# A change to a kernel

A Trainium2 kernel in raw Bass. Each change is traced through the code before it is run; then its result is given, and at the end why.

## The inputs

From the reference program:

~~~python
kernel_name = 'mk_seq_preln_d1_jaxref_r8_7ce3b1'
~~~

The reference program's inputs, by name, type and shape:

~~~text
L0_attn_x: float32 [4, 1024, 128]
L0_attn_Wqkv: float32 [128, 384]
L0_attn_Wout: float32 [128, 128]
L0_ffn_group_centroids: float32 [8, 128]
L0_ffn_expert_centroids: float32 [32, 128]
L0_ffn_bias: float32 [32]
L0_ffn_wg: float32 [32, 128, 256]
L0_ffn_wu: float32 [32, 128, 256]
L0_ffn_wd: float32 [32, 256, 128]
L0_ffn_sg: float32 [128, 256]
L0_ffn_su: float32 [128, 256]
L0_ffn_sd: float32 [256, 128]
~~~

## The kernel

This version passes the check below. Parts that the changes do not touch are left out, as marked.

~~~python
from collections import namedtuple
from contextlib import ExitStack
import concourse.bass as bass
from concourse import mybir
F32 = mybir.dt.float32
F32R = mybir.dt.float32r
BF16 = mybir.dt.bfloat16
U32 = mybir.dt.uint32
ALU = mybir.AluOpType
ACT = mybir.ActivationFunctionType
AX = mybir.AxisListType
P = 128
H, DH, WIN = 16, 8, 64
HALF = DH // 2
STRIP = 64
NS = P // STRIP
NG = H // NS
NPART = 6
Q_SLOTS = ((0, 1, 3), (3, 1, 2), (5, 1, 1))
K_SLOTS = ((1, 2, 3), (0, 4, 2), (2, 1, 1))
PEN_ROW = NPART * DH
PW = 2 * P
NX = 4
NU = PW // P * H // 4
NEG = -1e30
NE, NGR, TOPG, TOPK = 32, 8, 4, 4
EPG = NE // NGR
FF = 256
EPS = 1e-5
Tile = namedtuple("Tile", "n half b")
def tile_of(half, b):
    return Tile(2 * half + b, half, b)
def constants(N, T):
    import numpy as np
# ... lines 35 to 45 left out
    fields = {
# ... lines 47 to 53 left out
        "numbers": np.tile(np.arange(NE), (P, 1)),
        "first": np.tile(np.arange(NE) * (cap // P), (P, 1)),
        "limit": np.tile((np.arange(NE) + 1) * cap, (P, 1)),
# ... lines 57 to 60 left out
    at, where = 0, {}
    for name, a in fields.items():
        where[name] = (at, a.shape[1])
        at += a.shape[1]
    return np.concatenate([np.asarray(a, np.float32) for a in fields.values()], 1), where, cap
def block_kernel(nc, x, w_qkv, w_out, group_c, expert_c, bias, w_g, w_u, w_d, s_g, s_u, s_d, const, out, where, cap):
    BT, T, D = x.shape
    N = BT * T
    NT = N // P
    NP = N // PW
    NSLOT = NE * cap
    ST = cap // P
    ROW = D + 2
    OOB = float(1 << 20)
    QK_SCALE = float(DH) ** -0.5
    CH = cap // 2
    TAB = where["cos"][0]
    NM = N // 512
    DRAIN = 4
    EARLY = 6
    NR = 16
    CSTEPS = 2
    GROUPS = ((0, 2), (2, 4), (4, 12), (12, 20), (20, 28), (28, 32))
    def group_of(n):
        return [g for g, (first, last) in enumerate(GROUPS) if first <= 2 * n < last][0]
    NB = 3
    NZERO = 8
    FILL_ROWS = (0, 64, 112, P)
    NFILL = 4
    assert all(n * ST >= PW * k for k, n in enumerate(FILL_ROWS[:3])) and cap <= 3 * PW
    assert D == P and cap % P == 0 and NT % 2 == 0 and H * DH == D and T % PW == 0 and T // PW == NX
    x_v = x.rearrange("b (t p) d -> p (b t) d", p=P)
    out_v = out.rearrange("b (t p) d -> p (b t) d", p=P)
    slots_d = nc.dram_tensor("expert_slots", [NSLOT, ROW], F32, kind="Internal").ap()
    pairs_d = nc.dram_tensor("pair_results", [N * TOPK, D], F32, kind="Internal").ap()
    q_d = nc.dram_tensor("rotated_queries", [NP, NPART, DH, NS, NG * PW], BF16, kind="Internal").ap()
    k_d = nc.dram_tensor("rotated_keys", [NP, NPART, DH, NS, NG * (WIN + PW)], BF16, kind="Internal").ap()
    slots_v = slots_d.rearrange("(e p j) c -> e p (j c)", p=P, j=ST)
    pairs_v = pairs_d.rearrange("(p t k) d -> t p (k d)", p=P, k=TOPK)
    with ExitStack() as ctx:
        def sb(name, shape, dt=F32, stack=None):
            return (stack or ctx).enter_context(nc.sbuf_tensor(name, shape, dt))
        def sem(name):
            return ctx.enter_context(nc.semaphore(name))
        bank_pairs = [ctx.enter_context(nc.psum_tensor(f"banks{i}", [P, 2, 512], F32)) for i in range(4)]
        bank = [bank_pairs[i // 2][:, i % 2] for i in range(8)]
# ... lines 107 to 110 left out
        def field(name):
            at, n = where[name]
            return cst[:, at:at + n]
        ident = field("ident")
        numbers = field("numbers")
# ... lines 116 to 184 left out
        wgu = sb("wgu", [P, 2, 2, FF])
        wdn = sb("wdn", [P, 2, 2, D])
        fill = sb("fill", [P, ST, ROW])
        zero = sb("zero", [P, TOPK * D])
        xg = sb("xg", [P, 2, ST, ROW])
        ypair = sb("ypair", [P, 2, ST, 2])
        yidx = sb("yidx", [P, 2, ST], U32)
        with ExitStack() as attention_only:
            qS = sb("qS", [P, NX, NG, PW], BF16, attention_only)
# ... lines 194 to 197 left out
        xgT_parts = sb("xgT_parts", [P, 2, 2, cap], F32R)
        hact = sb("hact", [P, 2, 2, cap])
        sact = sb("sact", [P, 2, 2, 512])
        yout = sb("yout", [P, 2, ST, D])
        rload = sb("rload", [P, NR, TOPK, D])
        results = [rload[:, 2 * c:2 * c + 2] for c in range(NR // 2)]
# ... lines 204 to 209 left out
        pos_read slots slot_ready sh_gu sh_act sh_mul sh_down sh_added
        xgT_done xgT_hi xgT_lo wgu_hi wgu_lo gu_done h_act h_mul down_done y_evac ypair_ready yidx_ready half_sum comb_step stored""".split()
        S = namedtuple("Semaphores", names)(*[sem(n) for n in names])
        strips = [sem(f"strips{b}") for b in range(NX)]
        filled = [sem(f"filled{b}") for b in range(len(FILL_ROWS) - 1)]
        dispatched = [sem(f"dispatched{b}") for b in range(NB)]
        wgu_arrived = [sem(f"wgu_arrived{b}") for b in range(2)]
        wdn_arrived = [sem(f"wdn_arrived{b}") for b in range(2)]
        xg_arrived = [sem(f"xg_arrived{b}") for b in range(2)]
        y_sent = [sem(f"y_sent{b}") for b in range(2)]
        r_arrived = [sem(f"r_arrived{b}") for b in range(NR // 2)]
        def wait(eng, s, value):
            if not (isinstance(value, int) and value < 1):
                eng.wait_ge(s, value)
        def hold(eng):
            eng.nop(nofuse=True)
        def attention_steps(step):
            for tau in range(-1, NP + 6):
                step(*[tau - k if 0 <= tau - k < NP else None for k in (-1, 0, 2, 3, 4, 5, 6)])
        def lagged_steps(eng, step, count, ahead):
            FIRST = 3
            LAST = FIRST + (count - 1 - FIRST) // 2 * 2
            lags = range(-1 if ahead else 0, 2)
            def straight(n):
                step(*[tile_of((n - k) // 2, (n - k) % 2) if 0 <= n - k < count else None for k in lags])
            for n in range(-1 if ahead else 0, FIRST):
                straight(n)
            with eng.Fori(0, (LAST - FIRST) // 2) as i:
                for c in range(2):
                    step(*[tile_of(i + (FIRST + c - k) // 2, (FIRST + c - k) % 2) for k in lags])
            for n in range(LAST, count + 1):
                straight(n)
        block = ctx.enter_context(nc.Block())
        @block.sync
        def _(sp):
# ... lines 245 to 251 left out
            def load_wgu(e, c):
                sp.dma_start(wgu[:, c, 0], w_g[e]).then_inc(wgu_arrived[c], 16)
                sp.dma_start(wgu[:, c, 1], w_u[e]).then_inc(wgu_arrived[c], 16)
            def load_wdn(e, c):
                sp.dma_start(wdn[:, c], w_d[e].rearrange("(h p) n -> p h n", p=P)).then_inc(wdn_arrived[c], 16)
            def load_slots(e, c):
                sp.dma_start(xg[:, c].rearrange("p j c -> p (j c)"), slots_v[e]).then_inc(xg_arrived[c], 16)
            def zero_pairs():
                per = NT // NZERO
                for i in range(NZERO):
                    sp.dma_start(pairs_d.rearrange("(p t k) d -> p t (k d)", p=P, k=TOPK)[:, i * per:(i + 1) * per],
                                 zero[:, :].unsqueeze(1).broadcast_to([P, per, TOPK * D])).then_inc(S.zeroed, 16)
            def fill_slots(part, first, last):
                per = NE // NFILL
                lo, hi = FILL_ROWS[part:part + 2]
                for i in range(first, last):
                    sp.dma_start(slots_v[i * per:(i + 1) * per, lo:hi].rearrange("e p c -> p e c"),
                                 fill[lo:hi, :, :].rearrange("p j c -> p (j c)").unsqueeze(1)
                                 .broadcast_to([hi - lo, per, ST * ROW])).then_inc(filled[part], 16)
            def write_part(m, a):
                for w, (to, (first, step, count), lead) in enumerate(((q_d, Q_SLOTS[a], WIN), (k_d, K_SLOTS[a], 0))):
                    if w and a == 0:
                        sp.wait_ge(S.key_lead, m + 1)
                    rows = to[m, first:first + step * (count - 1) + 1:step].rearrange("n d s (g t) -> (d s g) n t", g=NG)
                    sp.dma_start(rows, parts[:, m % 2, a, w, lead:].unsqueeze(1)
                                 .broadcast_to([P, count, WIN + PW - lead])).then_inc(S.qk_written, 16)
# ... lines 278 to 307 left out
            zero_pairs()
            for b in range(NB):
                sp.wait_ge(dispatched[b], 16 * 2 * TOPK * len(range(b, NP, NB)))
            for e in range(2):
                load_slots(e, e)
            def reload(e, c):
                sp.wait_ge(S.xgT_done, 2 * (e - 1))
                sp.wait_ge(S.ypair_ready, e - 1)
                load_slots(e, c)
                sp.wait_ge(S.wgu_lo, e - 1)
                load_wgu(e, c)
            def reload_down(e, c):
                sp.wait_ge(S.down_done, e - 1)
                load_wdn(e, c)
            reload(2, 0)
            with sp.Fori(0, (NE - 4) // 2) as i:
                for k in (3, 4):
                    reload(2 * i + k, k % 2)
                    reload_down(2 * i + (k - 1), (k - 1) % 2)
            reload(NE - 1, 1)
            reload_down(NE - 2, 0)
            reload_down(NE - 1, 1)
            for b in range(2):
                sp.wait_ge(y_sent[b], 16 * ST * (NE // 2))
            sp.wait_ge(S.zeroed, 16 * NZERO)
            pairs_in = pairs_d.rearrange("(p t k) d -> p t (k d)", p=P, k=TOPK)
            def load_results(q):
                c = q % (NR // 2)
                sp.dma_start(results[c].rearrange("p t k d -> p (t k d)"),
                             pairs_in[:, 2 * q:2 * q + 2, :].rearrange("p t c -> p (t c)")).then_inc(r_arrived[c], 16)
# ... lines 338 to 343 left out
        def _(pool):
# ... lines 345 to 353 left out
            def first_power(group):
                first, last = GROUPS[group]
                pool.wait_ge(S.ve1_ready, group + 1)
                pool.wait_ge(S.cent_len, 1)
                g.tensor_tensor(pn[:, first:last], ve1[:, first:last], mhalf[:, 0:last - first], ALU.pow).then_inc(S.n_pow, 1)
            first_power(0)
            first_power(1)
# ... lines 361 to 370 left out
            def step(n, f, p, s, w, r, z):
                y = z - 1 if z is not None and 0 < z and z - 1 + 4 < NP else None
                def dispatch(m, j, k):
                    g.indirect_dma_start(
                        out=slots_d, out_offset=bass.IndirectOffsetOnAxis(ap=sidx[:, m % NB, j, k:k + 1], axis=0),
                        in_=xfe[:, m % NB, j, k, :], in_offset=None, bounds_check=NSLOT - 1,
                        oob_is_err=False).then_inc(dispatched[m % NB], 16)
                def paced(maxima_done):
                    if p is not None:
                        pool.wait_ge(S.p1_reduced, NU * p + maxima_done)
                        hold(pool)
# ... lines 382 to 385 left out
                def marked():
                    pool.wait_ge(S.route, 16 * r + 16)
                    wait(pool, S.pos_done, r)
                    if r == 0:
                        pool.wait_ge(S.casts, 6)
                    g.tensor_tensor(oh2[:, :, :, :], oh[:, :, 0:2], oh[:, :, 2:TOPK], ALU.add).then_inc(S.marks_added, 1)
                    pool.wait_ge(S.marks_added, 2 * r + 1)
                    m = marks[:, r % 2]
                    g.tensor_tensor(m[:, 1:3], oh2[:, :, 0], oh2[:, :, 1], ALU.add).then_inc(S.sel_ready, 1)
                    pool.wait_ge(S.sel_ready, r + 1)
                    wait(pool, S.acc_ready, r)
                    g.tensor_tensor(sum2[:, :], m[:, 1], m[:, 2], ALU.add).then_inc(S.marks_added, 1)
                    pool.wait_ge(S.marks_added, 2 * r + 2)
                    g.tensor_tensor(marks[:, 1 - r % 2, 0], m[:, 0], sum2[:, :], ALU.add).then_inc(S.acc_ready, 1)
                if y is not None:
                    paced(2)
                    dispatch(y, 1, 0)
                    if z is not None:
                        pool.wait_ge(S.pos_read, z + 1)
                        hold(pool)
                    dispatch(y, 1, 1)
                    paced(4)
                    dispatch(y, 1, 2)
                    if f is not None:
                        pool.wait_ge(S.rope_sum, f + 1)
                        hold(pool)
                    dispatch(y, 1, 3)
                if z is not None:
# ... lines 414 to 418 left out
                    pool.wait_ge(S.slot_ready, z + 1)
                    hold(pool)
                    paced(6)
                    dispatch(z, 0, 0)
                    if w is not None:
                        pool.wait_ge(S.ln2, 6 * w + 4)
                        hold(pool)
                    dispatch(z, 0, 1)
                    if n is not None:
                        pool.wait_ge(S.xn_ready, 2 * n + 2)
                        hold(pool)
                    dispatch(z, 0, 2)
                    paced(8)
# ... lines 432 to 434 left out
                            dispatch(z, 1, k)
                if w is not None:
                    pool.wait_ge(S.ln2, 6 * w + 6)
                    if w == 0:
                        pool.wait_ge(S.powers_set, 3)
                    wait(pool, S.xf_ready, 2 * (w - 1))
                    wait(pool, S.unit_ready, w - 1)
                    g.tensor_tensor(pout[:, w % 2], pin[:, :, :], powers[:, :, :], ALU.pow).then_inc(S.w_pow, 1)
                if r is not None:
                    marked()
            attention_steps(step)
            pool.wait_ge(S.zeroed, 16 * NZERO)
            def scatter(e, c, more):
                pool.wait_ge(S.yidx_ready, e + 1)
                for j in range(ST):
                    if j == 3 and more:
                        pool.wait_ge(S.h_mul, 4 * e + 8)
                    pool.wait_ge(S.y_evac, ST * e + (j + 1))
                    hold(pool)
                    g.indirect_dma_start(
                        out=pairs_d, out_offset=bass.IndirectOffsetOnAxis(ap=yidx[:, c, j:j + 1], axis=0),
                        in_=yout[:, c, j, :], in_offset=None, bounds_check=N * TOPK - 1,
                        oob_is_err=False).then_inc(y_sent[c], 16)
            with pool.Fori(0, NE // 2 - 1) as i:
                for c in range(2):
                    scatter(2 * i + c, c, True)
            scatter(NE - 2, 0, True)
            scatter(NE - 1, 1, False)
        @block.scalar
        def _(act):
            a = nc.scalar
            act.dma_start(wqkv[:, :], w_qkv).then_inc(S.wqkv_loaded, 16)
            act.dma_start(cent[0:NGR, :], group_c).then_inc(S.cent_loaded, 16)
            act.dma_start(cent[NGR:NGR + NE, :], expert_c).then_inc(S.cent_loaded, 16)
            act.dma_start(wout[:, :], w_out).then_inc(S.attn_w_loaded, 16)
            act.dma_start(bias_b[:, :], bias.rearrange("(o e) -> o e", o=1).broadcast_to([P, NE]))\
               .then_inc(S.attn_w_loaded, 16)
            act.wait_ge(S.cent_loaded, 32)
            a.activation(cent_sq[:, :], cent[:, :], ACT.Square, accum_out=cent_n[:, 0:1]).then_inc(S.cent_sum, 1)
            act.wait_ge(S.const_loaded, 16)
            a.copy(vals[:, :, :, :, :, :].rearrange("p x j b h c -> p (x j b h c)"),
                   field("zero").broadcast_to([P, 2 * 2 * 2 * H * 32])).then_inc(S.vals_zero, 1)
            def shared_silu(m):
                for h in range(2):
                    act.wait_ge(S.sh_gu, 4 * m + (2 * h + 1))
                    wait(act, S.sh_down, m - 1)
                    a.activation(sact[:, m % 2, h], bank[h][:, :], ACT.Silu).then_inc(S.sh_act, 1)
            def step(n, f, p, s, w, r, z):
                def exponentials(j, c):
                    if s is not None:
                        wait(act, S.pv_done, 2 * (s - 1) + (j + 1))
                        for st in range(NS):
                            u = 4 * j + NS * c + st
                            act.wait_ge(S.p2_scores, NU * s + (u + 1))
                            a.activation(pt[:, u], bank[2 + st][:, :], ACT.Exp, scale=QK_SCALE).then_inc(S.exp_done, 1)
                def values_out(m, j):
                    if m is not None:
                        act.wait_ge(S.pv_done, 2 * m + (j + 1))
                        wait(act, S.pvT_done, 2 * m - 1 + j)
                        a.copy(pvT[:, j], bank[6][:, :]).then_inc(S.pv_evac, 1)
                def middle():
                    if f is not None:
                        act.wait_ge(S.split_rest, f + 1)
                        a.copy(parts[:, f % 2, 1, :, WIN:], r1[:, :, :]).then_inc(S.split_mid, 1)
# ... lines 499 to 502 left out
                if n is not None:
                    act.wait_ge(S.off1_ready, group_of(n) + 1)
                    wait(act, S.xnT_done, n)
                    for t in (2 * n, 2 * n + 1):
                        a.activation(xn[:, t % 2], x_all[:, t, :], ACT.Identity, bias=off1[:, t:t + 1], scale=pn[:, t:t + 1])\
                         .then_inc(S.xn_ready, 1)
                exponentials(0, 0)
                if r is not None:
                    act.wait_ge(S.off2_ready, r + 1)
                    wait(act, dispatched[r % NB], 16 * 2 * TOPK * (r // NB))
                    for j in range(2):
                        a.activation(xfe[:, r % NB, j, :, 0:D], x_all[:, 2 * r + j:2 * r + j + 1, :].broadcast_to([P, TOPK, D]),
                                     ACT.Identity, bias=off2[:, j:j + 1], scale=pout[:, r % 2, 0, j:j + 1])\
                         .then_inc(S.xf_ready, 1)
                if z is not None:
# ... lines 518 to 575 left out
                    act.wait_ge(S.mT_done, p + 1)
                    wait(act, S.p2_scores, NU * p)
                    a.copy(mT[:, :], bank[7][:, :].bitcast(BF16)[:, 0:PW]).then_inc(S.mT_evac, 1)
            attention_steps(step)
            for m in range(DRAIN, EARLY):
                shared_silu(m)
            def expert_step(en, e, ed):
                def silu(ch):
                    for h in range(2):
                        act.wait_ge(S.gu_done, 8 * e.n + (4 * ch + 2 * h + 1))
                        a.activation(hact[:, e.b, h, ch * CH:(ch + 1) * CH], bank[2 + h][:, 0:CH], ACT.Silu)\
                         .then_inc(S.h_act, 1)
                if en is not None:
                    act.wait_ge(wgu_arrived[en.b], 32 * (en.half + 1))
                    wait(act, S.gu_done, 8 * (en.n - 1))
                    a.copy(wgu_parts[:, en.b, 0], wgu[:, en.b]).then_inc(S.wgu_hi, 1)
                if e is not None:
                    wait(act, S.down_done, e.n - 1)
                    silu(0)
                if ed is not None:
                    act.wait_ge(S.down_done, ed.n + 1)
                    wait(act, y_sent[ed.b], 16 * ST * ed.half)
                    act.wait_ge(S.ypair_ready, ed.n + 1)
                    hold(act)
                    for j in range(ST):
                        a.activation(yout[:, ed.b, j], bank[6 + j // 4][:, j % 4 * D:(j % 4 + 1) * D], ACT.Copy,
                                     scale=ypair[:, ed.b, j, 1:2]).then_inc(S.y_evac, 1)
                if e is not None:
                    silu(1)
            lagged_steps(act, expert_step, NE, True)
            for m in range(EARLY, NM):
                shared_silu(m)
            with act.Fori(0, NT // 2) as i:
                act.wait_ge(S.comb_step, CSTEPS * (i + 1))
                act.dma_start(out_v[:, bass.ds(2 * i, 2), :], x_all[:, bass.ds(2 * i, 2), :]).then_inc(S.stored, 16)
            act.wait_ge(S.stored, 16 * NT // 2)
        @block.tensor
        def _(pe):
            mm = nc.tensor.matmul
            pe.wait_ge(S.const_loaded, 16)
            pe.wait_ge(S.wqkv_loaded, 16)
            def shared_gate_up(m):
# ... lines 618 to 622 left out
                for h in range(2):
                    cols = slice(h * P, (h + 1) * P)
                    wait(pe, S.sh_act, 2 * m + (h - 1) if m else 0)
                    mm(bank[h][:, :], sgw[:, cols], xfT_all[:, m * 512:(m + 1) * 512], start=True, stop=True).then_inc(S.sh_gu, 1)
                    wait(pe, S.sh_mul, 2 * m + (h - 1) if m else 0)
                    mm(bank[2 + h][:, :], suw[:, cols], xfT_all[:, m * 512:(m + 1) * 512], start=True, stop=True)\
                      .then_inc(S.sh_gu, 1)
            def shared_down(m):
                pe.wait_ge(S.sh_mul, 2 * m + 2)
                if m == 0:
                    pe.wait_ge(S.onorm, NP)
                if m == 1:
                    pe.wait_ge(S.x1_ready, NP)
                wait(pe, S.sh_added, m - 1)
                for j in range(4):
                    for h in range(2):
                        last = mm(bank[6 + m % 2][:, j * D:(j + 1) * D], sact[:, m % 2, h, j * P:(j + 1) * P], sdw[:, h, :],
                                  start=(h == 0), stop=(h == 1))
                last.then_inc(S.sh_down, 1)
            def step(n, f, p, s, w, r, z):
                def first_scores(j, c):
# ... lines 644 to 652 left out
                    for st in range(NS):
                        rows = slice(STRIP * st, STRIP * (st + 1))
                        for hb in range(2):
                            mm(bank[st][hb * WIN:(hb + 1) * WIN, :].rearrange("p (c j) -> p c j", c=4),
                               ident_b[rows, rows], maskq_b[rows, :].unsqueeze(1).broadcast_to([STRIP, 4, P]),
                               start=True, stop=False, skip_group_check=True)
# ... lines 659 to 716 left out
                def norm_turned():
                    pe.wait_ge(S.xn_ready, 2 * f + 2)
                    if z is not None:
                        pe.wait_ge(S.sc_ready, z + 1)
                    wait(pe, S.rope_s, f)
                    for j in range(2):
                        last = nc.tensor.transpose(bank[5][:, j * P:(j + 1) * P], xn[:, j], ident)
                    last.then_inc(S.xnT_done, 1)
                def projection_swapped():
                    pe.wait_ge(S.xnT_evac, f + 1)
                    if f == 0:
                        pe.wait_ge(S.swapped, 6)
                    for c in range(2):
                        last = mm(bank[5][:, c * PW:(c + 1) * PW], wsw[:, c], xT_all[:, WIN + f * PW:WIN + (f + 1) * PW],
                                  start=True, stop=True)
                    last.then_inc(S.proj_done, 1)
# ... lines 733 to 820 left out
                if p is not None:
# ... lines 822 to 826 left out
                    for j in range(2):
                        at = WIN + p * PW + j * P
                        last = mm(bank[4][:, j * D:(j + 1) * D], xT_all[:, at:at + P], wqkv[:, 2 * D:3 * D],
                                  start=True, stop=True)
                    last.then_inc(S.v_done, 1)
                if p is not None:
                    first_scores(1, 1)
                if r is not None:
                    pe.wait_ge(S.xfT_evac, r + 1)
                    for j in range(2):
                        at = PW + j * (NGR + NE)
                        last = mm(bank[5][:, at:at + NGR + NE], xfT_all[:, r * PW + j * P:r * PW + (j + 1) * P],
                                  centT[:, :], start=True, stop=True)
                    last.then_inc(S.router_done, 1)
                if w == NP - 1:
# ... lines 842 to 867 left out
            def expert_step(en, e, ed):
                def gate_up(ch):
                    for h in range(2):
                        for w in range(2):
                            wait(pe, (S.h_act, S.h_mul)[w],
                                 4 * e.n + (2 * ch + h - 1) if not isinstance(e.n, int) or e.n else 2 * ch + h - 1)
                            for wp, xp in ((0, 0), (0, 1), (1, 0)):
                                last = mm(bank[2 + 2 * w + h][:, 0:CH],
                                          wgu_parts[:, e.b, wp, w, h * P:(h + 1) * P],
                                          xgT_parts[:, e.b, xp, ch * CH:(ch + 1) * CH],
                                          start=(wp + xp == 0), stop=(wp == 1))
                            last.then_inc(S.gu_done, 1)
                if en is not None:
                    pe.wait_ge(xg_arrived[en.b], 16 * (en.half + 1))
                    wait(pe, S.xgT_lo, 2 * en.n)
                    for j in range(ST):
                        tt = nc.tensor.transpose(bank[j // 4][:, j % 4 * P:(j % 4 + 1) * P], xg[:, en.b, j, 0:D],
                                                 ident[:, :])
                        if j == 3 or j == ST - 1:
                            tt.then_inc(S.xgT_done, 1)
                if e is not None:
                    pe.wait_ge(S.wgu_hi, e.n + 1)
                    pe.wait_ge(S.wgu_lo, e.n + 1)
                    pe.wait_ge(S.xgT_lo, 2 * e.n + 2)
                    gate_up(0)
                if ed is not None:
                    pe.wait_ge(wdn_arrived[ed.b], 16 * (ed.half + 1))
                    pe.wait_ge(S.h_mul, 4 * ed.n + 4)
                    wait(pe, S.y_evac, ST * ed.n)
                    for j in range(ST):
                        for h in range(2):
                            last = mm(bank[6 + j // 4][:, j % 4 * D:(j % 4 + 1) * D],
                                      hact[:, ed.b, h, j * P:(j + 1) * P], wdn[:, ed.b, h, :],
                                      start=(h == 0), stop=(h == 1))
                    last.then_inc(S.down_done, 1)
                if e is not None:
                    gate_up(1)
            lagged_steps(pe, expert_step, NE, True)
            pe.wait_ge(S.h_act, 4 * NE)
            pe.wait_ge(S.h_mul, 4 * NE)
            pe.wait_ge(S.y_evac, ST * NE)
            for m in range(EARLY, NM):
                shared_gate_up(m)
                if m > EARLY:
                    shared_down(m - 1)
            shared_down(NM - 1)
        @block.vector
        def _(dve):
            v = nc.vector
            v.memset(ones_b[:, :], 1.0).then_inc(S.casts, 1)
            dve.wait_ge(S.wqkv_loaded, 16)
            for w in range(2):
# ... lines 920 to 923 left out
                v.tensor_copy(wp[:, w].rearrange("p (d s g) -> p d s g", s=NS, g=NG),
                              wqkv[:, w * D:(w + 1) * D].rearrange("p (g s d) -> p d s g", s=NS, d=DH))\
                 .then_inc(S.swapped, 1)
            def statistics(first, last):
                for t in range(first, last):
                    v.bn_stats(st1[:, t], x_all[:, t, :]).then_inc(S.st1_done, 1)
                for t in range(first, last):
                    dve.wait_ge(S.st1_done, t + 1)
                    hold(dve)
                    v.bn_aggr(mv1[:, t], st1[:, t]).then_inc(S.mv1_done, 1)
            def variances(group):
                first, last = GROUPS[group]
                dve.wait_ge(S.mv1_done, last)
                v.tensor_scalar(ve1[:, first:last], mv1[:, first:last, 1], EPS, None, ALU.add).then_inc(S.ve1_ready, 1)
            def offsets(group):
                first, last = GROUPS[group]
                dve.wait_ge(S.n_pow, group + 1)
                v.scalar_tensor_tensor(off1[:, first:last], mv1[:, first:last, 0], -1.0, pn[:, first:last], ALU.mult, ALU.mult)\
                 .then_inc(S.off1_ready, 1)
            dve.wait_ge(S.x_first, 16)
# ... lines 944 to 948 left out
            def shared_product(m):
                for h in range(2):
                    dve.wait_ge(S.sh_act, 2 * m + (h + 1))
                    dve.wait_ge(S.sh_gu, 4 * m + (2 * h + 2))
                    v.tensor_tensor(sact[:, m % 2, h], sact[:, m % 2, h], bank[2 + h][:, :], ALU.mult).then_inc(S.sh_mul, 1)
            def shared_add(m):
                dve.wait_ge(S.sh_down, m + 1)
                xs = x_all[:, 4 * m:4 * m + 4, :]
                v.tensor_tensor(xs, xs, bank[6 + m % 2][:, :].rearrange("p (t d) -> p t d", d=D), ALU.add)\
                 .then_inc(S.sh_added, 1)
            def step(n, f, p, s, w, r, z):
# ... lines 960 to 962 left out
                def maxima(j, c):
                    dve.wait_ge(S.p1_scores, NU * p + 4 * j + NS * (c + 1))
                    v.tensor_reduce(mx[:, j, :, 4 * c:4 * c + 4], bank_pairs[0][:, :, :].rearrange("p s (c j) -> p s c j", c=4),
                                    AX.X, ALU.max).then_inc(S.p1_reduced, NS)
                top = mx[:, :, :, :].rearrange("p j s g -> p (j s) g")
                minus_part = lambda part: mp[:, :, :, part * NG:(part + 1) * NG].rearrange("p j s g -> p (j s) g")
                def minus():
                    dve.wait_ge(S.p1_reduced, NU * (p + 1))
                    wait(dve, S.mT_done, p)
                    if p == 0:
                        dve.wait_ge(S.fills, 3)
                    v.tensor_scalar(minus_part(0), top, -1.0, None, ALU.mult).then_inc(S.negm, 1)
                    dve.wait_ge(S.negm, 2 * p + 1)
                    v.scalar_tensor_tensor(minus_part(1), top, -1.0, minus_part(0), ALU.mult,
                                           ALU.subtract).then_inc(S.negm, 1)
                def rotate():
# ... lines 979 to 988 left out
                    for q, (t, bk, done) in ((1, (tb, bank[5], S.rope_s)), (0, (ta, bank[4], S.rope_c))):
                        dve.wait_ge(S.proj_done, 2 * f + 2 - q)
                        v.tensor_tensor(t[:, :, :], bk[:, :].rearrange("p (c t) -> p c t", c=2),
                                        tabs[:, q:q + 1, at:at + PW].broadcast_to([P, 2, PW]), ALU.mult).then_inc(done, 1)
                        if group and q:
                            statistics(group[0] + 5, group[0] + 7)
# ... lines 995 to 1004 left out
                def rest():
                    dve.wait_ge(S.split_hi, f + 1)
                    wait(dve, S.split_mid, f)
                    v.tensor_tensor(r1[:, :, :], rr[:, :, :], parts[:, f % 2, 0, :, WIN:], ALU.subtract).then_inc(S.split_rest, 1)
                def low():
                    dve.wait_ge(S.split_mid, f + 1)
                    wait(dve, S.qk_written, 16 * 6 * (f - 1))
                    v.tensor_tensor(parts[:, f % 2, 2, :, WIN:], r1[:, :, :], parts[:, f % 2, 1, :, WIN:], ALU.subtract).then_inc(S.split_lo, 1)
                def normalise():
                    sums = bank_pairs[3][:, :, :].rearrange("p j (h d) -> p j h d", h=H)
                    dve.wait_ge(S.pvT_done, 2 * w + 2)
                    v.reciprocal(rec[:, :, :], sums[:, :, :, DH]).then_inc(S.recip, 1)
                    wait(dve, S.oT_done, w)
                    dve.wait_ge(S.recip, w + 1)
                    v.tensor_tensor(on[:, :, :].rearrange("p j (h d) -> p j h d", h=H), sums[:, :, :, 0:DH],
                                    rec[:, :, :].unsqueeze(3).broadcast_to([P, 2, H, DH]), ALU.mult).then_inc(S.onorm, 1)
                def add_attention():
                    dve.wait_ge(S.wout_done, w + 1)
                    xs = x_all[:, 2 * w:2 * w + 2, :]
                    v.tensor_tensor(xs, xs, bank[7][:, PW:2 * PW].rearrange("p (j d) -> p j d", j=2), ALU.add)\
                     .then_inc(S.x1_ready, 1)
                def second_stats():
                    dve.wait_ge(S.x1_ready, w + 1)
                    for j in range(2):
                        hold(dve)
                        v.bn_stats(st2[:, j], row(2 * w + j)).then_inc(S.ln2, 1)
                    for j in range(2):
                        dve.wait_ge(S.ln2, 6 * w + 1 + j)
                        hold(dve)
                        v.bn_aggr(mv2[:, w % 2, j], st2[:, j]).then_inc(S.ln2, 1)
                def lengths():
                    var = mv2[:, w % 2, :, 1]
                    dve.wait_ge(S.ln2, 6 * w + 4)
                    wait(dve, S.w_pow, w)
                    v.tensor_scalar(pin[:, 0:2], var.unsqueeze(1).broadcast_to([P, 2, 2]), EPS, None, ALU.add).then_inc(S.ln2, 1)
                    v.tensor_scalar(pin[:, 2], var, float(D), 1e-24 * EPS, ALU.mult, ALU.max).then_inc(S.ln2, 1)
                def second_norm():
                    dve.wait_ge(S.w_pow, r + 1)
                    wait(dve, S.xf_ready, 2 * r)
                    v.scalar_tensor_tensor(off2[:, :], mv2[:, r % 2, :, 0], -1.0, pout[:, r % 2, 0], ALU.mult, ALU.mult)\
                     .then_inc(S.off2_ready, 1)
                    v.tensor_tensor(unit[:, :], pout[:, r % 2, 1], pout[:, r % 2, 2], ALU.mult).then_inc(S.unit_ready, 1)
                def scores():
                    dve.wait_ge(S.router_done, r + 1)
                    dve.wait_ge(S.unit_ready, r + 1)
                    v.tensor_tensor(sc[:, :, :], bank[5][:, PW:PW + 2 * (NGR + NE)].rearrange("p (j e) -> p j e", j=2),
                                    unit[:, :].unsqueeze(2).broadcast_to([P, 2, NGR + NE]), ALU.mult)\
                     .then_inc(S.sc_ready, 1)
                    dve.wait_ge(S.sc_ready, r + 1)
                    if r == 0:
                        dve.wait_ge(S.attn_w_loaded, 16 * 2)
                    v.tensor_tensor(es[:, :, :], sc[:, :, NGR:NGR + NE],
                                    bias_b[:, :].unsqueeze(1).broadcast_to([P, 2, NE]), ALU.add).then_inc(S.route, 1)
# ... lines 1058 to 1072 left out
                def masked():
                    dve.wait_ge(S.route, 16 * r + 7)
                    v.tensor_scalar(gpen[:, :, :], gsel[:, :, :], 1e9, -1e9, ALU.mult, ALU.add).then_inc(S.route, 1)
                    v.tensor_tensor(by_group(es2[:, :, :]), by_group(es[:, :, :]),
                                    gsel[:, :, :].unsqueeze(3).broadcast_to([P, 2, NGR, EPG]), ALU.mult)\
                     .then_inc(S.route, 1)
                    dve.wait_ge(S.route, 16 * r + 9)
                    v.tensor_tensor(by_group(es[:, :, :]), by_group(es2[:, :, :]),
                                    gpen[:, :, :].unsqueeze(3).broadcast_to([P, 2, NGR, EPG]), ALU.add)\
                     .then_inc(S.route, 1)
                def experts():
                    dve.wait_ge(S.route, 16 * r + 10)
                    for j in range(2):
                        hold(dve)
                        v.max(em8[:, j], es[:, j]).then_inc(S.route, 1)
                    for j in range(2):
                        dve.wait_ge(S.route, 16 * r + 11 + j)
                        hold(dve)
                        v.max_index(ei8[:, j], em8[:, j], es[:, j]).then_inc(S.route, 1)
                    wait(dve, S.gate_exp, 2 * r)
                    v.tensor_tensor(ed4[:, :, :], em8[:, :, 0:TOPK], em8[:, :, 0:1].broadcast_to([P, 2, TOPK]),
                                    ALU.subtract).then_inc(S.route, 1)
                def mark():
                    dve.wait_ge(S.route, 16 * r + 14)
                    wait(dve, S.acc_ready, r)
                    v.tensor_tensor(oh[:, :, :, :], numbers.unsqueeze(1).unsqueeze(1).broadcast_to([P, 2, TOPK, NE]),
                                    ei8[:, :, 0:TOPK].unsqueeze(3).broadcast_to([P, 2, TOPK, NE]), ALU.is_equal)\
                     .then_inc(S.route, 1)
                def places():
                    dve.wait_ge(S.pos_done, z + 1)
                    both = bank[4][:, 0:2 * NE].rearrange("p (j e) -> p j e", j=2)
                    v.tensor_tensor(over[:, :, :], both, field("limit").unsqueeze(1).broadcast_to([P, 2, NE]), ALU.is_ge)\
                     .then_inc(S.slots, 1)
                    dve.wait_ge(S.slots, 2 * z + 1)
                    v.scalar_tensor_tensor(place[:, :, :], over[:, :, :], OOB, both, ALU.mult, ALU.add)\
                     .then_inc(S.pos_read, 1)
                def chosen():
                    dve.wait_ge(S.pos_read, z + 1)
                    v.tensor_tensor(ohp[:, :, :, :], oh[:, :, :, :],
                                    place[:, :, :].unsqueeze(2).broadcast_to([P, 2, TOPK, NE]), ALU.mult).then_inc(S.slots, 1)
                    dve.wait_ge(S.slots, 2 * z + 2)
                    wait(dve, dispatched[z % NB], 16 * 2 * TOPK * (z // NB))
                    with nc.allow_low_precision("one whole number and zeros"):
                        v.tensor_reduce(sidx[:, z % NB], ohp[:, :, :, :], AX.X, ALU.add).then_inc(S.slot_ready, 1)
                def gates():
                    dve.wait_ge(S.gate_exp, 2 * z + 2)
                    v.reciprocal(exr[:, :], exs[:, :]).then_inc(S.gate_done, 1)
                    dve.wait_ge(S.gate_done, 2 * z + 1)
                    v.tensor_tensor(xfe[:, z % NB, :, :, D + 1], ex4[:, :, :],
                                    exr[:, :].unsqueeze(2).broadcast_to([P, 2, TOPK]), ALU.mult).then_inc(S.gate_done, 1)
                def at(m, operation, *args):
                    if m is not None:
                        operation(*args)
# ... lines 1126 to 1168 left out
                if f == 0:
                    dve.wait_ge(S.const_loaded, 16)
                    for copy in (v.tensor_copy(ident_b[:, :], ident),
                                 v.tensor_copy(before_b[:, :], field("before")),
                                 v.tensor_copy(maskq_b[:, :], field("maskq")),
                                 v.tensor_copy(eye2_b[:, :], field("eye2")),
                                 v.tensor_copy(marks[:, 0, 0], field("first"))):
                        copy.then_inc(S.casts, 1)
                    dve.wait_ge(S.cent_len, 3)
# ... lines 1178 to 1200 left out
            def expert_step(en, e, ed):
                def times_up(ch):
                    for h in range(2):
                        dve.wait_ge(S.h_act, 4 * e.n + (2 * ch + h + 1))
                        dve.wait_ge(S.gu_done, 8 * e.n + (4 * ch + 2 * h + 2))
                        hs = hact[:, e.b, h, ch * CH:(ch + 1) * CH]
                        v.tensor_tensor(hs, hs, bank[4 + h][:, 0:CH], ALU.mult).then_inc(S.h_mul, 1)
                if ed is not None:
                    dve.wait_ge(S.ypair_ready, ed.n + 1)
                    wait(dve, y_sent[ed.b], 16 * ST * ed.half)
                    v.tensor_copy(yidx[:, ed.b], ypair[:, ed.b, :, 0]).then_inc(S.yidx_ready, 1)
                if en is not None:
                    dve.wait_ge(xg_arrived[en.b], 16 * (en.half + 1))
                    wait(dve, S.gu_done, 8 * (en.n - 1))
                    hi, lo = xgT_parts[:, en.b, 0], xgT_parts[:, en.b, 1]
                    halves = ((bank[0], 0, 4 * P), (bank[1], 4 * P, cap))
                    for q, (bk, at, to) in enumerate(halves):
                        dve.wait_ge(S.xgT_done, 2 * en.n + (q + 1))
                        v.tensor_copy(hi[:, at:to], bk[:, 0:to - at]).then_inc(S.xgT_hi, 1)
                    for q, (bk, at, to) in enumerate(halves):
                        dve.wait_ge(S.xgT_hi, 2 * en.n + (q + 1))
                        v.tensor_tensor(lo[:, at:to], bk[:, 0:to - at], hi[:, at:to].bitcast(F32), ALU.subtract)\
                         .then_inc(S.xgT_lo, 1)
                if e is not None:
                    times_up(0)
                if en is not None:
                    dve.wait_ge(S.wgu_hi, en.n + 1)
                    v.tensor_tensor(wgu_parts[:, en.b, 1], wgu[:, en.b], wgu_parts[:, en.b, 0].bitcast(F32),
                                    ALU.subtract).then_inc(S.wgu_lo, 1)
                if e is not None:
                    times_up(1)
                if en is not None:
                    wait(dve, S.yidx_ready, en.n - 1)
                    wait(dve, S.y_evac, ST * (en.n - 1))
                    v.tensor_copy(ypair[:, en.b], xg[:, en.b, :, D:ROW]).then_inc(S.ypair_ready, 1)
            lagged_steps(dve, expert_step, NE, True)
            for m in range(EARLY, NM):
                shared_product(m)
# ... lines 1239 to 1243 left out
_INS = ["L0_attn_x", "L0_attn_Wqkv", "L0_attn_Wout", "L0_ffn_group_centroids", "L0_ffn_expert_centroids",
        "L0_ffn_bias", "L0_ffn_wg", "L0_ffn_wu", "L0_ffn_wd", "L0_ffn_sg", "L0_ffn_su", "L0_ffn_sd"]
def kernel(**inputs):
# ... lines 1247 to 1249 left out
    from concourse.bass_utils import run_bass_kernel_spmd as _run
    nc = _bacc.Bacc("TRN2", target_bir_lowering=False, num_devices=1)
    arrays, args = {}, []
    for name in _INS:
        a = _np.ascontiguousarray(inputs[name])
        arrays[f"in_{name}_dram"] = a
        args.append(nc.dram_tensor(f"in_{name}_dram", a.shape, _mybir.dt.from_np(a.dtype), kind="ExternalInput").ap())
# ... lines 1257 to 1259 left out
    args.append(nc.dram_tensor("constants_dram", const.shape, _mybir.dt.float32, kind="ExternalInput").ap())
    args.append(nc.dram_tensor("out_0_dram", shape, _mybir.dt.float32, kind="ExternalOutput").ap())
    block_kernel(nc, *args, where, cap)
    r = _run(nc, [arrays], core_ids=[0])
    return r.results[0]["out_0_dram"]
~~~

## The check

Each version is built for the chip and then run in the instruction-level simulator with its race detector on. The run must end, and the outputs must be finite and agree with the reference within bounds. A version can fail by a data race, a semaphore race, a deadlock, NaN or inf, wrong values, a read of memory that it has not written, or a refusal by the build. The simulator fills memory that was never written with NaN and refuses most reads of bytes that still belong to an earlier tile.

## Change 1, to the kernel above

~~~diff
--- before.py
+++ after.py
@@ -80,6 +80,7 @@
     EARLY = 6
     NR = 16
     CSTEPS = 2
+    FIRST_DOWN = 3
     GROUPS = ((0, 2), (2, 4), (4, 12), (12, 20), (20, 28), (28, 32))
     def group_of(n):
         return [g for g, (first, last) in enumerate(GROUPS) if first <= 2 * n < last][0]
@@ -317,7 +318,7 @@
                 sp.wait_ge(S.wgu_lo, e - 1)
                 load_wgu(e, c)
             def reload_down(e, c):
-                sp.wait_ge(S.down_done, e - 1)
+                sp.wait_ge(S.down_done, 2 * (e - 1))
                 load_wdn(e, c)
             reload(2, 0)
             with sp.Fori(0, (NE - 4) // 2) as i:
@@ -444,11 +445,9 @@
                     marked()
             attention_steps(step)
             pool.wait_ge(S.zeroed, 16 * NZERO)
-            def scatter(e, c, more):
+            def scatter(e, c):
                 pool.wait_ge(S.yidx_ready, e + 1)
                 for j in range(ST):
-                    if j == 3 and more:
-                        pool.wait_ge(S.h_mul, 4 * e + 8)
                     pool.wait_ge(S.y_evac, ST * e + (j + 1))
                     hold(pool)
                     g.indirect_dma_start(
@@ -457,9 +456,9 @@
                         oob_is_err=False).then_inc(y_sent[c], 16)
             with pool.Fori(0, NE // 2 - 1) as i:
                 for c in range(2):
-                    scatter(2 * i + c, c, True)
-            scatter(NE - 2, 0, True)
-            scatter(NE - 1, 1, False)
+                    scatter(2 * i + c, c)
+            scatter(NE - 2, 0)
+            scatter(NE - 1, 1)
         @block.scalar
         def _(act):
             a = nc.scalar
@@ -585,23 +584,28 @@
                         act.wait_ge(S.gu_done, 8 * e.n + (4 * ch + 2 * h + 1))
                         a.activation(hact[:, e.b, h, ch * CH:(ch + 1) * CH], bank[2 + h][:, 0:CH], ACT.Silu)\
                          .then_inc(S.h_act, 1)
+                def results_out(first, last):
+                    hold(act)
+                    for j in range(first, last):
+                        a.activation(yout[:, ed.b, j], bank[6 + j // 4][:, j % 4 * D:(j % 4 + 1) * D], ACT.Copy,
+                                     scale=ypair[:, ed.b, j, 1:2]).then_inc(S.y_evac, 1)
                 if en is not None:
                     act.wait_ge(wgu_arrived[en.b], 32 * (en.half + 1))
                     wait(act, S.gu_done, 8 * (en.n - 1))
                     a.copy(wgu_parts[:, en.b, 0], wgu[:, en.b]).then_inc(S.wgu_hi, 1)
                 if e is not None:
-                    wait(act, S.down_done, e.n - 1)
+                    wait(act, S.down_done, 2 * (e.n - 1))
                     silu(0)
                 if ed is not None:
-                    act.wait_ge(S.down_done, ed.n + 1)
                     wait(act, y_sent[ed.b], 16 * ST * ed.half)
                     act.wait_ge(S.ypair_ready, ed.n + 1)
-                    hold(act)
-                    for j in range(ST):
-                        a.activation(yout[:, ed.b, j], bank[6 + j // 4][:, j % 4 * D:(j % 4 + 1) * D], ACT.Copy,
-                                     scale=ypair[:, ed.b, j, 1:2]).then_inc(S.y_evac, 1)
+                    act.wait_ge(S.down_done, 2 * ed.n + 1)
+                    results_out(0, FIRST_DOWN)
                 if e is not None:
                     silu(1)
+                if ed is not None:
+                    act.wait_ge(S.down_done, 2 * ed.n + 2)
+                    results_out(FIRST_DOWN, ST)
             lagged_steps(act, expert_step, NE, True)
             for m in range(EARLY, NM):
                 shared_silu(m)
@@ -877,6 +881,13 @@
                                           xgT_parts[:, e.b, xp, ch * CH:(ch + 1) * CH],
                                           start=(wp + xp == 0), stop=(wp == 1))
                             last.then_inc(S.gu_done, 1)
+                def down(first, last):
+                    for j in range(first, last):
+                        for h in range(2):
+                            done = mm(bank[6 + j // 4][:, j % 4 * D:(j % 4 + 1) * D],
+                                      hact[:, ed.b, h, j * P:(j + 1) * P], wdn[:, ed.b, h, :],
+                                      start=(h == 0), stop=(h == 1))
+                    done.then_inc(S.down_done, 1)
                 if en is not None:
                     pe.wait_ge(xg_arrived[en.b], 16 * (en.half + 1))
                     wait(pe, S.xgT_lo, 2 * en.n)
@@ -893,15 +904,13 @@
                 if ed is not None:
                     pe.wait_ge(wdn_arrived[ed.b], 16 * (ed.half + 1))
                     pe.wait_ge(S.h_mul, 4 * ed.n + 4)
-                    wait(pe, S.y_evac, ST * ed.n)
-                    for j in range(ST):
-                        for h in range(2):
-                            last = mm(bank[6 + j // 4][:, j % 4 * D:(j % 4 + 1) * D],
-                                      hact[:, ed.b, h, j * P:(j + 1) * P], wdn[:, ed.b, h, :],
-                                      start=(h == 0), stop=(h == 1))
-                    last.then_inc(S.down_done, 1)
+                    wait(pe, S.y_evac, ST * ed.n - (ST - FIRST_DOWN))
+                    down(0, FIRST_DOWN)
                 if e is not None:
                     gate_up(1)
+                if ed is not None:
+                    wait(pe, S.y_evac, ST * ed.n)
+                    down(FIRST_DOWN, ST)
             lagged_steps(pe, expert_step, NE, True)
             pe.wait_ge(S.h_act, 4 * NE)
             pe.wait_ge(S.h_mul, 4 * NE)
@@ -1217,13 +1226,13 @@
                     for q, (bk, at, to) in enumerate(halves):
                         dve.wait_ge(S.xgT_done, 2 * en.n + (q + 1))
                         v.tensor_copy(hi[:, at:to], bk[:, 0:to - at]).then_inc(S.xgT_hi, 1)
+                if e is not None:
+                    times_up(0)
+                if en is not None:
                     for q, (bk, at, to) in enumerate(halves):
                         dve.wait_ge(S.xgT_hi, 2 * en.n + (q + 1))
                         v.tensor_tensor(lo[:, at:to], bk[:, 0:to - at], hi[:, at:to].bitcast(F32), ALU.subtract)\
                          .then_inc(S.xgT_lo, 1)
-                if e is not None:
-                    times_up(0)
-                if en is not None:
                     dve.wait_ge(S.wgu_hi, en.n + 1)
                     v.tensor_tensor(wgu_parts[:, en.b, 1], wgu[:, en.b], wgu_parts[:, en.b, 0].bitcast(F32),
                                     ALU.subtract).then_inc(S.wgu_lo, 1)
~~~

### Trace

1. The diff, in order.
   - `FIRST_DOWN = 3` is new.
   - `reload_down` waits on `down_done` at `2 * (e - 1)`.
   - `scatter` loses `more` and its `h_mul` wait.
   - ScalarE: `results_out(first, last)` reads banks 6 and 7 in two parts around `silu(1)`. `silu(0)` waits on the doubled `down_done`.
   - TensorE: `down(first, last)` writes banks 6 and 7 in two parts around `gate_up(1)`, each part giving one `down_done`. The `y_evac` wait is split.
   - VectorE: `times_up(0)` moves ahead of the `xgT_lo` subtractions that read banks 0 and 1.

2. Sizes. `assert all(n * ST >= PW * k ...)` with rows 64 and 112 needs 64·ST ≥ 256 and 112·ST ≥ 512, so ST ≥ 5. `cap <= 3 * PW` gives ST ≤ 6. Block j goes to `bank[6 + j // 4]` at columns (j % 4)·128. Blocks 0..3 are in bank 6, and 4 and up in bank 7. The first part is j = 0, 1, 2; the second is j = 3, 4 and perhaps 5. Bank 6 is therefore shared between the two parts: columns 0..383 in one, 384..511 in the other.

3. Do the `down_done` counts agree? Expert n raises it to 2n+1 and then 2n+2. `reload_down(e)` overwrites the buffer of expert e−2, whose last product gives 2(e−2)+2 = 2(e−1). For e = 2 the value is 2, and for e = 31 it is 60; both match. `silu(0)` overwrites `hact[:, e.b]`, last read by expert e−2, again 2(e−1). At e = 0 and 1 `wait` skips a value below 1. All readers of `down_done` shown are converted.

4. Is `scatter` still ordered? The removed `pool.wait_ge(S.h_mul, 4 * e + 8)` concerned no operand of the scatter. `yidx_ready` at e+1 and `y_evac` at ST·e+j+1 cover `yidx` and `yout`. ScalarE issues all j of one expert before any j of the next, so the numbering by ST·e+j holds. Reuse of `yout` is held by `wait(act, y_sent[ed.b], 16 * ST * ed.half)`, which counts every scatter of that buffer. This closes.

5. Can the moved VectorE code deadlock? In the trip en = 5, e = 4, ed = 3, `times_up(0)` needs `h_act` 17 and 18 and `gu_done` 34 and 36. TensorE's `gate_up(0)` for expert 4 needs `xgT_lo` 10 and `wgu_lo` 5, both made in the previous trip. ScalarE's `silu(0)` needs `down_done` 6, expert 2's second part, at the end of TensorE's previous trip. None waits for the postponed `xgT_lo` 11 and 12.

6. The same trip further. TensorE's first down needs `h_mul` 16 (previous trip) and `y_evac` 3·ST−(ST−3) = 2·ST+3, expert 2's first part, previous trip. `gate_up(1)` needs `h_act` and `h_mul` 17 and 18 at most. The second down needs `y_evac` 3·ST, all of expert 2, which ScalarE finishes at the end of its previous trip. VectorE's closing `wait(dve, S.y_evac, ST * (en.n - 1))` is 4·ST, expert 3's second part; ScalarE gives it after `silu(1)`, and by then TensorE has needed only `times_up(0)`. `silu(1)` needs `gu_done` 37 and 39, both from `gate_up(1)`. No cycle appears.

7. First and last trips. At ed = 0 the waits are 0−(ST−3) and 0, both skipped. At n = 32 only ed = 31 exists: first down, second down, then `y_evac` reaches 32·ST, which the tail waits for. What ran in bank 6 before the experts is partly in left-out lines, and the first wait there was skipped before too. The counts end correctly.

8. Are `xgT_parts` and banks 0 and 1 safe? The hi and lo writes follow `wait(dve, S.gu_done, 8 * (en.n - 1))`, which covers the readers of that buffer. The next transposes wait for `xgT_lo` at 2·en.n, so they still follow the postponed reads. Keeping `ypair` until `y_evac` ST·(en−1) protects both parts' scale reads.

9. Does the second down meet ScalarE's first read in bank 6? In the ed = 3 trip ScalarE waits for `down_done` 7 and then reads `bank[6 + j // 4]` for j = 0, 1, 2. TensorE, after giving 7, runs `gate_up(1)` and then tests `wait(pe, S.y_evac, ST * ed.n)` = 3·ST. The reads in question would raise it to 3·ST+1..3·ST+3, so that wait does not cover them.

10. Could `gate_up(1)` order them indirectly? Its largest waits are `h_act` 18 and `h_mul` 18, given by `silu(0)` and `times_up(0)`, and ScalarE issues `silu(0)` before `results_out(0, 3)`. Nothing in it depends on `silu(1)`, which comes after those reads. So the j = 3 matmul writes bank 6, columns 384..511, with no order against ScalarE's reads of columns 0..383. The Trainium skill's page on PSUM states that TensorE writing and ScalarE reading one bank and quadrant together is a collision even at disjoint columns, and warns to guard by bank × quadrant and not by address.

11. The other direction. In the next trip (ed = 4), `down(0, 3)` waits for `y_evac` 4·ST−(ST−3) = 3·ST+3 and `h_mul` 20. ScalarE's read of j = 3 for expert 3 yields 3·ST+4. `h_mul` 20 follows from `silu(1)`, issued before `results_out(3, ST)`. The `gate_up(0)` ahead of it needs `wgu_hi` 6, produced at the start of ScalarE's previous trip. Columns 0..383 of bank 6 can thus be written while columns 384..511 are read. This is a second unordered pair in the same bank.

12. Do the values survive apart from the collision? Each 128-column group finishes its two matmuls before the next `start=True`, so cleared bits harm no open sum. Element addresses are disjoint and each block is evacuated before it is overwritten. Numerically the schedule is right; the fault lies only in bank access. Actual overlap in time depends on how long `gate_up` lasts, but no semaphore excludes it.

13. Weighing. Counters, buffers and progress close. What remains is bank 6, shared by the two parts since 3 is not a multiple of 4, and unordered in both directions for most experts. The forecast is a data race in the form of a PSUM bank conflict between TensorE's writes and ScalarE's copies. The doubt is whether the detector judges these disjoint columns by bank and by order, or only by actual overlap.

Verdict before the run: it fails with a data race (chance of passing: 20 in 100).

### Result

The version failed with a data race.

~~~text
PsumBankConflict: PSUM bank conflict (core 0): Activation READ(banks3) and the earlier PE WRITE(banks3) both use PSUM bank 6, partitions 0-31, and nothing orders them: the earlier instruction is PE instruction #4576 and engine Activation is only synchronized with PE instructions through #4562.
Prior Instruction I-8083 :  PE Matmult out=[dt.float32@banks3_set+384:[[1024, 128], [1, 128]]] in=[dt.float32@wdn_set+128:[[512, 128], [1, 128]], dt.float32@hact_set+1024:[[2560, 128], [1, 128]]] start_tensor_calc=False stop_tensor_calc=True tile_size=(128, 128) tile_position=(0, 0) 
Current Instruction I-2549 : ACT Activation out=[dt.float32@yout_set:[[1280, 128], [1, 128]]] in=[dt.float32@banks3_set:[[1024, 128], [1, 128]], 0, dt.float32@ypair_set+1:[[20, 128], [1, 1]], 0] func=ActivationFunctionType.Copy  update:S[y_evac]++1
~~~

## Trying a fix

Steps 9 to 11 found this. The read of `banks3` offset 0 is j = 0; PE #4576 writes offset 384, j = 3. ScalarE is ordered through #4562, the last matmul of `down(0, 3)`; `gate_up(1)` adds 12, then two for j = 3. The split must fall between banks: 4.

~~~diff
--- before.py
+++ after.py
@@ -81,5 +81,5 @@
     NR = 16
     CSTEPS = 2
-    FIRST_DOWN = 3
+    FIRST_DOWN = 4
     GROUPS = ((0, 2), (2, 4), (4, 12), (12, 20), (20, 28), (28, 32))
     def group_of(n):
~~~

The first part then uses bank 6 alone and the second bank 7 alone. The first down waits for `y_evac` ST·ed−(ST−4), exactly the previous expert's four bank 6 reads; the second waits for ST·ed, all bank 7 reads. The `ypair` row of 20 gives ST = 5, so the second part keeps one block. The `down_done` counts and progress argument stay. The remaining risk is a hidden fault in left-out lines or in the reordered VectorE code. Chance of passing: 90 in 100.

The patched version passed the check.

The pass confirms that a split at block 4 satisfies the check; the patched version was not run on a chip. It cures both directions: bank 6 holds the first part, bank 7 the second. The split stays, but block 3 moves ahead of `gate_up(1)`, leaving one block behind it. "The split must fall between banks: 4" is too strong: at 3, waits for `ST * ed.n + FIRST_DOWN` and `ST * ed.n` would also order the pairs.

## Why change 1 failed

The rule that decides is order by bank and quadrant, stated by the check's message and the Trainium skill's PSUM page. By that page, overlapping accesses at disjoint columns also raise a hardware error and can return wrong reads; whether they overlap in time here was not measured. Before the change, all blocks were written before one `down_done`, and the next expert's writes waited for `ST * ed.n` copies.

The trace in hindsight. The forecast was right. Step 9 decided it, and step 10, which finds no order through `gate_up(1)`, holds too. The result settles step 13's doubt: the checker judges by bank and order, disjoint columns included. Of step 2's two sizes, the printed strides give ST = 5.

Step 11's reverse pair is real in the printed code but not shown by the message; the patched version lacks it, since the block 3 copy now counts in the first part, which the next expert's first down waits for. Step 7 left the bank's earlier use to left-out lines; the verdict did not rest on it.

To carry over. When a matmul group and its evacuation are split into parts with separate semaphore counts, check that each access is ordered against every access by another engine to the same PSUM bank and quadrant that could overlap it, even at disjoint columns. A split on a bank boundary removes the pairs between the parts, but each part still needs its own waits; a split inside a bank, with both parts in the same quadrant, needs waits across the parts as well.
